# A change to a kernel

A Trainium2 kernel in raw Bass. Each change is traced through the code before it is run; then its result is given, and at the end why.

## The inputs

The reference program's inputs, by name, type and shape:

~~~text
x: float32 [2, 256, 512]
ctx_4096: float32 [2, 512, 512]
L0_attn_norm_w: float32 [512]
L0_attn_in_proj_w: float32 [18560, 512]
L0_attn_conv_w: float32 [10240, 4]
L0_attn_conv_b: float32 [10240]
L0_attn_dt_bias: float32 [128]
L0_attn_A_log: float32 [128]
L0_attn_Dp: float32 [128]
L0_attn_gnorm_w: float32 [8192]
L0_attn_out_proj_w: float32 [512, 8192]
L0_xattn_Wq: float32 [512, 512]
L0_xattn_Wk: float32 [512, 128]
L0_xattn_Wv: float32 [512, 128]
L0_xattn_Wo: float32 [512, 512]
L0_ffn_gate_w: float32 [513, 3]
L0_ffn_gate_b: float32 [3]
L0_ffn_w1: float32 [3, 512, 512]
L0_ffn_b1: float32 [3, 512]
L0_ffn_w2: float32 [3, 512, 512]
L0_ffn_b2: float32 [3, 512]
~~~

## The kernel

This version passes the check below. Parts that the changes do not touch are left out, as marked.

~~~python
from contextlib import ExitStack
import concourse.bass as bass
from concourse import mybir
ALU = mybir.AluOpType
ACT = mybir.ActivationFunctionType
AX = mybir.AxisListType
F32 = mybir.dt.float32
BF16 = mybir.dt.bfloat16
F32R = mybir.dt.float32r
P = 128
NB, SEQ, D = 2, 256, 512
T = NB * SEQ
TT = T // P
KD = D // P
HEADS, HD, GROUPS, NST = 128, 64, 8, 128
DIN = HEADS * HD
TILES = DIN // P
U = TILES // GROUPS
HG = HEADS // GROUPS
KC = 4
GCH = DIN // GROUPS
EPS = 1e-5
EB = SEQ
CS = 512
# ... lines 25 to 27 left out
KVW = KVH * AD
SCALE = AD ** -0.5
NE = 3
VIS = int(SEQ * 0.3)
# ... lines 32 to 37 stand in the diff
        x_acc = ctx.enter_context(nc.sbuf_tensor("x_acc", [P, TT, D], F32))
        early = EarlyInputs(nc, ctx)
        ssm_block(nc, A, x_acc, early)
        attention_ffn_block(nc, A, x_acc, early)
class EarlyInputs:
    def __init__(self, nc, ctx):
        self.space = ctx.enter_context(nc.sbuf_tensor("early_space", [P, HG * T], F32))
        self.loaded = ctx.enter_context(nc.semaphore("early_loaded"))
        at = 0
        def place(width):
            nonlocal at
            part = self.space[:, at:at + KD * width].rearrange("p (k o) -> p k o", k=KD)
            at += KD * width
            return part
        self.ctxT, self.wk, self.wv, self.wq = place(CT), place(KVW), place(KVW), place(D)
def ssm_block(nc, A, x_acc, early):
    acs_rows = nc.dram_tensor("acs_rows", [HEADS, T], F32).ap()
    exp_acs = nc.dram_tensor("exp_acs", [HEADS, NB, P], F32).ap()
    with ExitStack() as ctx:
        def sb(name, shape, dt=F32):
            return ctx.enter_context(nc.sbuf_tensor(name, shape, dt))
        def sem(name):
            return ctx.enter_context(nc.semaphore(name))
        def bank(name):
            return ctx.enter_context(nc.psum_tensor(name, [P, 512], F32))
        proj_ps = [bank("proj_ps0"), bank("proj_ps1")]
        tr_ps = bank("tr_ps")
        y_ps = bank("y_ps")
# ... lines 66 to 68 left out
        ones = sb("ones", [P, P])
        norm_w = sb("norm_w", [P, KD])
        conv_w = sb("conv_w", [P, TILES + 2 * GROUPS, KC])
        conv_b = sb("conv_b", [P, TILES + 2 * GROUPS])
        d_skip = sb("d_skip", [P, TILES])
        gnorm = sb("gnorm", [P, TILES])
        dt_bias = sb("dt_bias", [P, 1])
        a_log = sb("a_log", [P, 1])
        h_hi = sb("h_hi", [P, KD, T], F32R)
# ... lines 78 to 84 stand in the diff
        wo_raw = sb("wo_raw", [P, 2, 2, D])
        wo_hi = sb("wo_hi", [P, 2, D], F32R)
        wo_lo = sb("wo_lo", [P, 2, D], F32R)
        off_mat = sb("off_mat", [P, 2, 2, NB, P])
        bT = sb("bT", [P, T])
        cT = sb("cT", [P, T])
        cb = sb("cb", [P, T])
        cb_off = sb("cb_off", [P, NB, P])
        m_mat = sb("m_mat", [P, HG, T])
        conv_acc = sb("conv_acc", [P, 2, T])
        hid = sb("hid", [P, 2, T])
        gate = sb("gate", [P, 2, T])
        hc = sb("hc", [P, 2, TT, P])
        hcd = sb("hcd", [P, 2, NB, P])
        y_tmp = sb("y_tmp", [P, 2, T])
        y_hi = sb("y_hi", [P, 2, T], F32R)
        y_lo = sb("y_lo", [P, 2, T], F32R)
        sq = sb("sq", [P, T])
        sq_sum = sb("sq_sum", [P, T])
        mean_sq = sb("mean_sq", [P, TT])
        rstd_g = sb("rstd_g", [P, TT])
        minus_half = sb("minus_half", [P, 8])
# ... lines 107 to 122 left out
        dtT = m_mat[:, 11, :]
        acs = m_mat[:, 12, :]
        decT = m_mat[:, 14, 0:NB * P]
        eT = m_mat[:, 14, NB * P:2 * NB * P]
        aT = m_mat[:, 15, :]
        sq_junk = y_tmp[:, 0, :]
        w_dt = gate[:, 0, :].rearrange("p (k o) -> p k o", k=KD)
        hT = [conv_acc[:, 0, :], conv_acc[:, 1, :], hid[:, 0, :], hid[:, 1, :]]
        x_tok = wo_raw[:].rearrange("p a b d -> p (a b) d")
# ... lines 132 to 138 stand in the diff
        pe_step = sem("pe_step")
        proj_ready = sem("proj_ready"); exp_done = sem("exp_done")
        tap_done = sem("tap_done"); conv_step = sem("conv_step"); conv_done = sem("conv_done")
        hid_ready = sem("hid_ready"); gate_done = sem("gate_done")
        tr_ready = sem("tr_ready"); hc_done = sem("hc_done"); hcd_done = sem("hcd_done")
        cb_ready = sem("cb_ready"); cb_done = sem("cb_done"); m_done = sem("m_done")
        y_ready = sem("y_ready"); within_done = sem("within_done")
        y_hi_done = sem("y_hi_done"); y_lo_done = sem("y_lo_done"); gated = sem("gated"); sq_done = sem("sq_done")
        squared = sem("squared"); wo_hi_done = sem("wo_hi_done"); wo_lo_done = sem("wo_lo_done"); ss_ready = sem("ss_ready"); ms_done = sem("ms_done")
        rstd_ready = sem("rstd_ready"); out_step = sem("out_step"); out_ready = sem("out_ready"); out_added = sem("out_added")
        block = ctx.enter_context(nc.Block())
        HV = 2 * PAIRS
        def hid_half(u):
            return 2 + 2 * u
        def gate_half(u):
            return 3 + 2 * u
        @block.sync
        def _(sp):
# ... lines 157 to 183 left out
            sp.wait_ge(vec_step, V["acs"])
# ... lines 185 to 188 left out
            sp.wait_ge(vec_step, V["start"])
# ... lines 190 to 195 left out
            def refill_w(g, j):
                sp.wait_ge(w_lo_done, HV * g + 2 * (j - WR) + 2)
                load_w(g, j)
            def refill_wo(g, q):
                sp.wait_ge(wo_lo_done, U * g + 2 * (q - 2) + 2)
                load_wo(g, q)
            def refill_tile(g, u, last):
                sp.wait_ge(y_ready, U * g + u + 1)
                if not last or u < U - 2:
# ... lines 205 to 232 stand in the diff
            nc.gpsimd.memset(minus_half[:], -0.5).then_inc(pool_step, 1)
# ... lines 234 to 301 stand in the diff
        def _(act):
            act.wait_ge(s_x, 16)
            for t in range(TT):
# ... lines 305 to 310 left out
            act.wait_ge(vec_step, V["u"])
            nc.scalar.activation(dt_abs, dt_u, ACT.Abs).then_inc(act_step, 1)
            act.wait_ge(act_step, 6)
            nc.scalar.activation(dt_e, dt_abs, ACT.Exp, scale=-1.0).then_inc(act_step, 1)
            act.wait_ge(vec_step, V["acs"])
            for b in range(NB):
                last = acs[:, b * EB + P - 1:b * EB + P]
                nc.scalar.activation(decT[:, b * P:(b + 1) * P], acs[:, b * EB:b * EB + P], ACT.Exp, bias=last,
                                     scale=-1.0).then_inc(act_step, 1)
            nc.scalar.activation(eT.rearrange("p (b t) -> p b t", b=NB),
                                 acs.rearrange("p (b t) -> p b t", b=NB)[:, :, P:2 * P], ACT.Exp).then_inc(act_step, 1)
            act.wait_ge(s_chan, 4 * 16)
# ... lines 323 to 327 left out
            def split_hi(g, n):
                j = n // 2
                act.wait_ge(w_loaded[j % WR], 16 * (PAIRS // WR * g + j // WR + 1))
                act.wait_ge(proj_ready, HV * g + n + 1)
                nc.scalar.copy(w_hi[:, n % WR].rearrange("p k o -> p (k o)"),
                               w_raw[:, j % WR, n % 2].rearrange("p k o -> p (k o)")).then_inc(w_hi_done, 1)
            def tap(g, n, col, ps):
                act.wait_ge(proj_ready, HV * g + (hid_half(n - 2) if n >= 2 else n) + 1 + WR)
                act.wait_ge(hid_ready, (U + 2) * g + max(n - 1, 0) + 1)
                nc.scalar.activation(conv_acc[:, n % 2, :], ps[:], ACT.Identity, bias=conv_b[:, col],
                                     scale=conv_w[:, col, KC - 1]).then_inc(tap_done, 1)
            def tap_b(g):
                tap(g, 0, bass.ds(TILES + g, 1), proj_ps[0])
            def tap_c(g):
                tap(g, 1, bass.ds(TILES + GROUPS + g, 1), proj_ps[1])
            def tap_hid(g, u):
                tap(g, 2 + u, bass.ds(g * U + u, 1), proj_ps[0])
# ... lines 345 to 347 left out
            def silu_bc(g, n):
                silu(g, n, bT[:] if n == 0 else cT[:])
            def silu_hid(g, u):
                silu(g, 2 + u, hid[:, u % 2, :])
            def silu_gate(g, u):
                act.wait_ge(proj_ready, HV * g + gate_half(u) + 1 + WR)
                nc.scalar.activation(gate[:, u % 2, :], proj_ps[1][:], ACT.Silu).then_inc(gate_done, 1)
            def scale_wo(g, u):
                if u % 2 == 0:
                    act.wait_ge(wo_loaded[u // 2 % 2], 16 * (2 * g + u // 4 + 1))
                if u >= 2:
                    act.wait_ge(out_step, (U - 1) * g + u - 1)
                nc.scalar.activation(wo_hi[:, u % 2, :], wo_raw[:, u // 2 % 2, u % 2, :], ACT.Copy,
                                     scale=gnorm[:, bass.ds(g * U + u, 1)]).then_inc(wo_hi_done, 1)
            def high_y(g, u):
                act.wait_ge(gated, U * g + u + 1)
                if u >= 2:
                    act.wait_ge(out_step, (U - 1) * g + u - 1)
                nc.scalar.copy(y_hi[:, u % 2, :], y_tmp[:, u % 2, :]).then_inc(y_hi_done, 1)
            def square(g, u):
                act.wait_ge(gated, U * g + u + 1)
# ... lines 369 to 378 stand in the diff
                                     ).then_inc(exp_done, 1)
# ... lines 380 to 447 stand in the diff
            def step(ins, name=None, wait=True):
                n[0] += 1
                ins.then_inc(vec_step, 1)
                if name:
                    assert V[name] == n[0], (name, n[0])
                if wait:
                    dve.wait_ge(vec_step, n[0])
            step(nc.vector.memset(ones[:], 1.0))
# ... lines 456 to 478 left out
            step(nc.vector.scalar_tensor_tensor(dtT, dt_u, 0.0, dt_s, ALU.max, ALU.add), "dtT")
            dve.wait_ge(act_step, 5)
            step(nc.vector.tensor_scalar(a_neg[:], a_exp[:], -1.0, None, ALU.mult))
            step(nc.vector.tensor_scalar(aT, dtT, a_neg[:], None, ALU.mult))
            for c in range(TT):
                step(nc.vector.tensor_tensor_scan(acs[:, c * P:(c + 1) * P], ones[:], aT[:, c * P:(c + 1) * P],
                                                  0.0, ALU.mult, ALU.add), "acs" if c == TT - 1 else None)
            dve.wait_ge(pe_step, E["dt_tr"])
            step(nc.vector.tensor_copy(dt_tok[:], tr_ps[:].rearrange("p (c h) -> p c h", c=TT)))
# ... lines 488 to 494 stand in the diff
            nc.vector.memset(lead[:, 6:7], 0.0).then_inc(proj_ready, WR)
            nc.vector.memset(lead[:, 7:8], 0.0).then_inc(sq_done, 1)
            for k in range(KD):
                dve.wait_ge(h_split, k + 1)
                nc.vector.tensor_tensor(h_lo[:, k, :], hT[k], h_hi[:, k, :].bitcast(F32), ALU.subtract
                                        ).then_inc(h_low, 1)
            def split_lo(g, n):
                dve.wait_ge(w_hi_done, HV * g + n + 1)
                nc.vector.tensor_tensor(w_lo[:, n % WR].rearrange("p k o -> p (k o)"),
                                        w_raw[:, n // 2 % WR, n % 2].rearrange("p k o -> p (k o)"),
                                        w_hi[:, n % WR].rearrange("p k o -> p (k o)").bitcast(F32), ALU.subtract
                                        ).then_inc(w_lo_done, 1)
# ... lines 507 to 521 left out
            def conv_bc(g, n, between=None):
                conv(g, n, bass.ds(TILES + GROUPS * n + g, 1), proj_ps[n], between)
            def conv_hid(g, u, between=None):
                conv(g, 2 + u, bass.ds(g * U + u, 1), proj_ps[0], between)
            def to_tokens(g, u):
                dve.wait_ge(tr_ready, U * g + u + 1)
                nc.vector.tensor_tensor(
                    hc[:, u % 2].rearrange("p c (h d) -> p c h d", h=2),
# ... lines 530 to 535 stand in the diff
            def within(g, u):
                dve.wait_ge(y_ready, U * g + u + 1)
                if u >= 2:
                    dve.wait_ge(y_lo_done, U * g + u - 1 + 1)
                    dve.wait_ge(squared, U * g + u - 1)
                nc.vector.scalar_tensor_tensor(y_tmp[:, u % 2, :], hid[:, u % 2, :],
                                               d_skip[:, bass.ds(g * U + u, 1)], y_ps[:], ALU.mult, ALU.add
                                               ).then_inc(within_done, 1)
            def low_wo(g, u):
                dve.wait_ge(wo_hi_done, U * g + u + 1)
                nc.vector.scalar_tensor_tensor(wo_lo[:, u % 2, :], wo_raw[:, u // 2 % 2, u % 2, :],
                                               gnorm[:, bass.ds(g * U + u, 1)], wo_hi[:, u % 2, :].bitcast(F32),
                                               ALU.mult, ALU.subtract).then_inc(wo_lo_done, 1)
            def odd_dif(g, u):
                dve.wait_ge(row_loaded[u], 16 * g + 16)
                row = m_mat[:, 2 * u + 1, :].rearrange("p (c t) -> p c t", c=TT)
# ... lines 552 to 629 stand in the diff
            for t in range(TT):
                step(nc.vector.bn_aggr(mv[:, t, :], bn6[:, t, :]), wait=t == TT - 1)
            step(nc.vector.tensor_scalar(ss[:], mv[:, :, 1], EPS, None, ALU.add), "var")
            dve.wait_ge(pool_step, 3)
            for t in range(TT):
                step(nc.vector.tensor_scalar(x_acc[:, t, :], x_acc[:, t, :], mv[:, t, 0:1], rs[:, t:t + 1],
                                             ALU.subtract, ALU.mult), "ln" if t == TT - 1 else None, wait=False)
        @block.tensor
        def _(pe):
            pe.wait_ge(vec_step, V["xn"])
            pe.wait_ge(s_const, 5 * 16)
            for k in range(KD):
                if k >= 2:
                    pe.wait_ge(vec_step, V["hT%d" % (k - 2)])
# ... lines 644 to 647 left out
            pe.wait_ge(vec_step, V["hT%d" % (KD - 1)])
# ... lines 649 to 664 left out
            pe.wait_ge(vec_step, V["start"])
            pe.wait_ge(h_low, KD)
            pe.wait_ge(s_chan, 4 * 16)
            def project(g, n, ks=range(KD)):
                ps = proj_ps[n % 2]
                if 0 in ks:
                    pe.wait_ge(w_lo_done, HV * g + n + 1)
                    if n == 0:
                        pe.wait_ge(conv_done, (U + 2) * g + 1)
                    elif n == 1:
                        pe.wait_ge(gate_done, U * g + 1)
                    elif n == 3:
                        pe.wait_ge(conv_done, (U + 2) * g + 2 + 1)
                    elif n % 2:
                        pe.wait_ge(gate_done, U * g + (n - 3) // 2 + 1)
# ... lines 680 to 682 left out
                for k in ks:
                    for i, (w, h) in enumerate(((w_hi, h_hi), (w_hi, h_lo), (w_lo, h_hi))):
                        ins = nc.tensor.matmul(ps[:], w[:, n % WR, k, :], h[:, k, :], start=k == 0 and i == 0,
# ... lines 686 to 708 stand in the diff
                    ins = nc.tensor.transpose(tr_ps[:, cols], hid[:, u % 2, cols], ident[:])
                ins.then_inc(tr_ready, 1)
            def within(g, u):
                if u == 0:
                    pe.wait_ge(cb_done, 2 * g + 1)
                else:
                    pe.wait_ge(within_done, U * g + u)
                pe.wait_ge(hc_done, U * g + u + 1)
                pe.wait_ge(m_done, HG * g + 2 * u + 2)
                pe.wait_ge(off_mat_done, U * g + u + 1)
                pe.wait_ge(hcd_done, U * g + u + 1)
                for c in range(TT):
                    cols = slice(c * P, (c + 1) * P)
# ... lines 722 to 731 left out
            def out_proj(g, u):
                pe.wait_ge(wo_lo_done, U * g + u + 1)
                pe.wait_ge(y_lo_done, U * g + u + 1 + 1)
                for t in range(TT):
                    if u == 0:
                        pe.wait_ge(out_added, TT * g + t + 1)
                    for i, (y, w) in enumerate(((y_hi, wo_hi), (y_hi, wo_lo), (y_lo, wo_hi))):
                        ins = nc.tensor.matmul(out_ps[t][:], y[:, u % 2, t * P:(t + 1) * P], w[:, u % 2, :],
                                               start=u == 0 and i == 0, stop=u == U - 1 and i == 2)
                    if u == U - 1:
                        ins.then_inc(out_ready, 1)
# ... lines 743 to 784 stand in the diff
    TERMS = ((0, 0), (0, 1), (1, 0), (1, 1), (0, 2), (2, 0))
    ROWS = len(TERMS) * AD
    with ExitStack() as ctx:
        def sb(name, shape, dt=F32):
            return ctx.enter_context(nc.sbuf_tensor(name, shape, dt))
        def sem(name):
            return ctx.enter_context(nc.semaphore(name))
# ... lines 792 to 794 left out
        odd_ps = ctx.enter_context(nc.psum_tensor("odd_ps", [P, 512], F32))
# ... lines 796 to 810 left out
        first = sb("first", [P, P])
# ... lines 812 to 834 left out
        minus_half = sb("minus_halfb", [P, 8])
# ... lines 836 to 919 left out
        def _(pool):
# ... lines 921 to 926 left out
            def split_max(kv):
# ... lines 928 to 931 left out
                at = 5 * kv
# ... lines 933 to 953 left out
        def _(act):
# ... lines 955 to 971 left out
            def exps(kv, n):
                act.wait_ge(sc_ready, 8 * kv + n + 1)
                nc.scalar.activation(probs[:, n % 2, :], sc_ps[n % 2][:].rearrange("p a k -> p (a k)"), ACT.Exp
                                     ).then_inc(probs_done, 1)
# ... lines 976 to 1006 left out
        def _(dve):
# ... lines 1008 to 1016 left out
            for b in range(NB):
                cols = slice(b * CS, (b + 1) * CS)
# ... lines 1019 to 1083 left out
            def layernorm(n, done):
                at = 9 * n
# ... lines 1086 to 1112 left out
            sums = odd_ps[:, 0:2 * NB].rearrange("p (b s) -> p b s", b=NB)
# ... lines 1114 to 1164 left out
        def _(pe):
# ... lines 1166 to 1227 left out
            def values(kv, s, n):
# ... lines 1229 to 1233 left out
                for h in range(REP):
                    at = h * SEQ
# ... lines 1236 to 1343 left out
V = {"ms": 2, "xn": 6, "x2": 7, "hT0": 8, "hT1": 9, "hT2": 10, "hT3": 11, "u": 12, "dtT": 26, "acs": 32,
     "start": 35, "var": 44, "ln": 48}
S = {"eT": 10}
# ... lines 1347 to 1408 left out
~~~

## The check

Each version is built for the chip and then run in the instruction-level simulator with its race detector on. The run must end, and the outputs must be finite and agree with the reference within bounds. A version can fail by a data race, a semaphore race, a deadlock, NaN or inf, wrong values, a read of memory that it has not written, or a refusal by the build. The simulator fills memory that was never written with NaN and refuses most reads of bytes that still belong to an earlier tile. The race detector takes semaphore waits and drains, with what follows from them, as order. Queue order serves between TensorE's matmuls and transposes, except in the row-tile case below; on another engine it does not order a compute instruction's write after an earlier compute instruction's read, whatever the distance. It also counts as data races, when nothing orders them, two engines on one PSUM bank and 32-partition quadrant, reads included; two matmuls from different row tiles of one tiling mode into one bank and quadrant; and two Pool instructions in which different Q7 cores both read or both write the same 16 partitions, the cores being counted from each operand's start partition. A wait on an engine's compute instruction covers its earlier compute instructions. Most reads of SBUF or PSUM bytes last written under another tensor's name are refused, padding included.

## Change 1, to the kernel above

~~~diff
--- before.py
+++ after.py
@@ -32,6 +32,19 @@
 SEL_B = 35
 RING = 3
 PAIRS = U + 1
+SLOTS = PAIRS
+ABS_AT = {5: (0,), 6: (1,), 7: (2,), 8: (3, 4), 1: (5,), 2: (6,), 3: (7,)}
+ODD_AT = {4: (0,), 5: (1,), 6: (2,), 7: (3, 4), 0: (5,), 1: (6,), 2: (7,)}
+EXP_AT = {0: (0, 1, 2, 3), 4: (4, 5, 6, 7)}
+class Slot:
+    def __init__(self, s, g, before=None, new=True):
+        self.s, self.g, self.before, self.new = s, g, before, new
+    def tile(self, k):
+        u = self.s - k
+        if u >= 0:
+            return (self.g, u) if self.new and u < U else None
+        u += SLOTS
+        return (self.before, u) if self.before is not None and u < U else None
 WR = 3
 def decoder_program(nc, A):
     with ExitStack() as ctx:
@@ -78,7 +91,7 @@
         h_lo = sb("h_lo", [P, KD, T], F32R)
         dt_tok = sb("dt_tok", [P, TT, HEADS])
         acs_tok = sb("acs_tok", [P, TT, HEADS])
-        dec_tok = sb("dec_tok", [P, NB, HEADS])
+        dtd_tok = sb("dtd_tok", [P, NB, HEADS])
         w_raw = sb("w_raw", [P, WR, 2, KD, P])
         w_hi = sb("w_hi", [P, WR, KD, P], F32R)
         w_lo = sb("w_lo", [P, WR, KD, P], F32R)
@@ -132,7 +145,7 @@
         h_split = sem("h_split"); h_low = sem("h_low"); s_const = sem("s_const"); s_chan = sem("s_chan"); s_x = sem("s_x"); s_wdt = sem("s_wdt")
         w_loaded = [sem(f"w_loaded{i}") for i in range(WR)]
         w_hi_done = sem("w_hi_done"); w_lo_done = sem("w_lo_done")
-        row_loaded = [sem(f"row_loaded{u}") for u in range(U)]; dif_even = sem("dif_even"); dif_odd = sem("dif_odd"); abs_done = sem("abs_done")
+        row_loaded = [sem(f"row_loaded{u}") for u in range(U)]; dif_odd = sem("dif_odd"); abs_done = sem("abs_done")
         e_loaded = [sem(f"e_loaded{i}") for i in range(2)]; off_mat_done = sem("off_mat_done"); wo_loaded = [sem(f"wo_loaded{i}") for i in range(2)]
         scratch_out = sem("scratch_out");
         act_step = sem("act_step"); vec_step = sem("vec_step"); pool_step = sem("pool_step")
@@ -205,28 +218,32 @@
                     load_e(g + (u + 2) // U, (u + 2) % U)
                 if not last:
                     load_rows(g + 1, u)
+            def slot(at, last=False):
+                s, g = at.s, at.g
+                if s + 4 < PAIRS:
+                    refill_w(g, s + 4)
+                elif not last:
+                    refill_w(g + 1, s + 4 - PAIRS)
+                if s in (4, 6):
+                    refill_wo(g, s // 2)
+                elif s == 8 and not last:
+                    refill_wo(g + 1, 0)
+                elif s == 1 and at.before is not None:
+                    refill_wo(g, 1)
+                if at.tile(3):
+                    refill_tile(*at.tile(3), last)
             refill_w(0, 3)
-            def group(g, last):
-                refill_w(g, 4)
-                refill_w(g, 5)
-                for u in range(U - 1):
-                    if u < 3:
-                        refill_w(g, u + 6)
-                    elif not last:
-                        refill_w(g + 1, u - 3)
-                    if u in (1, 3):
-                        refill_wo(g, 2 + u // 2)
-                    elif u == 5 and not last:
-                        refill_wo(g + 1, 0)
-                    refill_tile(g, u, last)
-                if not last:
-                    refill_tile(g, U - 1, last)
-                    refill_wo(g + 1, 1)
+            for s in range(3):
+                slot(Slot(s, 0))
             with sp.Fori(0, GROUPS - 1) as g:
-                group(g, False)
+                for s in range(3, SLOTS):
+                    slot(Slot(s, g))
+                for s in range(3):
+                    slot(Slot(s, g + 1, g))
             for name, dst in (("wk", early.wk), ("ctxT", early.ctxT), ("wv", early.wv), ("wq", early.wq)):
                 sp.dma_start(dst, A[name]).then_inc(early.loaded, 16)
-            group(GROUPS - 1, True)
+            for s in range(3, SLOTS):
+                slot(Slot(s, GROUPS - 1), True)
             sp.wait_ge(vec_step, V["ln"])
         @block.gpsimd
         def _(pool):
@@ -234,68 +251,55 @@
             pool.wait_ge(pool_step, 1)
             pool.wait_ge(vec_step, V["ms"])
             nc.gpsimd.tensor_tensor(rs[:], ss[:], minus_half[:, 0:TT], ALU.pow).then_inc(pool_step, 1)
-            def even_dif(g, u):
-                pool.wait_ge(row_loaded[u], 16 * g + 16)
-                row = m_mat[:, 2 * u, :].rearrange("p (c t) -> p c t", c=TT)
-                nc.gpsimd.tensor_tensor(row, row, acs_tok[:, :, bass.ds(g * HG + 2 * u, 1)].to_broadcast([P, TT, P]),
-                                        ALU.subtract).then_inc(dif_even, 1)
-            pool.wait_ge(vec_step, V["start"])
-            for u in range(4):
-                even_dif(0, u)
-            def group(g, last):
-                def off_matrix(u):
-                    pool.wait_ge(e_loaded[u % 2], 16 * (U // 2 * g + u // 2 + 1))
-                    if u == 0:
-                        pool.wait_ge(cb_done, 2 * g + 2)
-                    nc.gpsimd.tensor_tensor(off_mat[:, u % 2], off_mat[:, u % 2],
-                                            cb_off[:].unsqueeze(1).to_broadcast([P, 2, NB, P]), ALU.mult
-                                            ).then_inc(off_mat_done, 1)
-                def decay(u):
-                    pool.wait_ge(hc_done, U * g + u + 1)
-                    for hh in range(2):
-                        ins = nc.gpsimd.tensor_tensor(
-                            hcd[:, u % 2, :, hh * HD:(hh + 1) * HD], hc[:, u % 2, 0:TT:2, hh * HD:(hh + 1) * HD],
-                            dec_tok[:, :, bass.ds(g * HG + 2 * u + hh, 1)].to_broadcast([P, NB, HD]), ALU.mult)
-                    ins.then_inc(hcd_done, 1)
-                def gated_y(u):
-                    pool.wait_ge(within_done, U * g + u + 1)
-                    pool.wait_ge(gate_done, U * g + u + 1 + 1)
-                    nc.gpsimd.tensor_tensor(y_tmp[:, u % 2, :], y_tmp[:, u % 2, :], gate[:, u % 2, :],
-                                            ALU.mult).then_inc(gated, 1)
-                def low_y(u):
-                    pool.wait_ge(y_hi_done, U * g + u + 1)
-                    nc.gpsimd.tensor_tensor(y_lo[:, u % 2, :], y_tmp[:, u % 2, :], y_hi[:, u % 2, :].bitcast(F32),
-                                            ALU.subtract).then_inc(y_lo_done, 1)
-                def add_sq(u):
-                    pool.wait_ge(squared, U * g + u + 1)
-                    if u:
-                        pool.wait_ge(sq_done, U * g + u + 1)
-                        nc.gpsimd.tensor_tensor(sq_sum[:], sq_sum[:], sq[:], ALU.add).then_inc(sq_done, 1)
-                    else:
-                        nc.gpsimd.tensor_tensor(sq_sum[:].rearrange("p (c t) -> p c t", c=TT),
-                                                sq[:].rearrange("p (c t) -> p c t", c=TT),
-                                                ones[:].unsqueeze(1).to_broadcast([P, TT, P]), ALU.mult
-                                                ).then_inc(sq_done, 1)
-                for u in range(U):
-                    decay(u)
-                    if u:
-                        gated_y(u - 1)
-                        low_y(u - 1)
-                    off_matrix(u)
-                    if u:
-                        add_sq(u - 1)
-                    if u < U // 2:
-                        even_dif(g, u + U // 2)
-                    elif not last:
-                        even_dif(g + 1, u - U // 2)
-                gated_y(U - 1)
-                low_y(U - 1)
-                add_sq(U - 1)
-                pool.wait_ge(ms_done, g + 1 + 1)
-                nc.gpsimd.tensor_tensor(rstd_g[:], mean_sq[:], minus_half[:, 0:TT], ALU.pow).then_inc(rstd_ready, 1)
+            def off_matrix(g, u):
+                pool.wait_ge(e_loaded[u % 2], 16 * (U // 2 * g + u // 2 + 1))
+                if u == 0:
+                    pool.wait_ge(cb_done, 2 * g + 2)
+                nc.gpsimd.tensor_tensor(off_mat[:, u % 2], off_mat[:, u % 2],
+                                        cb_off[:].unsqueeze(1).to_broadcast([P, 2, NB, P]), ALU.mult
+                                        ).then_inc(off_mat_done, 1)
+            def gated_y(g, u):
+                pool.wait_ge(within_done, U * g + u + 1)
+                pool.wait_ge(gate_done, U * g + u + 1 + 1)
+                nc.gpsimd.tensor_tensor(y_tmp[:, u % 2, :], y_tmp[:, u % 2, :], gate[:, u % 2, :],
+                                        ALU.mult).then_inc(gated, 1)
+            def low_y(g, u):
+                pool.wait_ge(y_hi_done, U * g + u + 1)
+                nc.gpsimd.tensor_tensor(y_lo[:, u % 2, :], y_tmp[:, u % 2, :], y_hi[:, u % 2, :].bitcast(F32),
+                                        ALU.subtract).then_inc(y_lo_done, 1)
+            def add_sq(g, u):
+                pool.wait_ge(squared, U * g + u + 1)
+                if u:
+                    pool.wait_ge(sq_done, U * g + u + 1)
+                    nc.gpsimd.tensor_tensor(sq_sum[:], sq_sum[:], sq[:], ALU.add).then_inc(sq_done, 1)
+                else:
+                    nc.gpsimd.tensor_tensor(sq_sum[:].rearrange("p (c t) -> p c t", c=TT),
+                                            sq[:].rearrange("p (c t) -> p c t", c=TT),
+                                            ones[:].unsqueeze(1).to_broadcast([P, TT, P]), ALU.mult
+                                            ).then_inc(sq_done, 1)
+            def slot(at):
+                if at.tile(3):
+                    gated_y(*at.tile(3))
+                if at.tile(2):
+                    off_matrix(*at.tile(2))
+                if at.tile(3):
+                    low_y(*at.tile(3))
+                    add_sq(*at.tile(3))
+                if at.s == 2 and at.before is not None:
+                    pool.wait_ge(ms_done, at.before + 1 + 1)
+                    nc.gpsimd.tensor_tensor(rstd_g[:], mean_sq[:], minus_half[:, 0:TT], ALU.pow
+                                            ).then_inc(rstd_ready, 1)
+            for s in range(3):
+                slot(Slot(s, 0))
             with pool.Fori(0, GROUPS - 1) as g:
-                group(g, False)
-            group(GROUPS - 1, True)
+                for s in range(3, SLOTS):
+                    slot(Slot(s, g))
+                for s in range(3):
+                    slot(Slot(s, g + 1, g))
+            for s in range(3, SLOTS):
+                slot(Slot(s, GROUPS - 1))
+            for s in range(3):
+                slot(Slot(s, GROUPS, GROUPS - 1, False))
             pool.wait_ge(vec_step, V["var"])
             nc.gpsimd.tensor_tensor(rs[:], ss[:], minus_half[:, 0:TT], ALU.pow).then_inc(pool_step, 1)
         @block.scalar
@@ -369,10 +373,13 @@
                 act.wait_ge(sq_done, U * g + u + 1)
                 nc.scalar.activation(sq[:], y_tmp[:, u % 2, :], ACT.Square).then_inc(squared, 1)
             def magnitudes(g, u):
-                act.wait_ge(dif_even, U * g + u + 1)
+                act.wait_ge(row_loaded[u], 16 * g + 16)
+                for c in range(TT):
+                    cols = slice(c * P, (c + 1) * P)
+                    nc.scalar.activation(m_mat[:, 2 * u, cols], m_mat[:, 2 * u, cols], ACT.Abs, scale=-1.0,
+                                         bias=acs_tok[:, c, bass.ds(g * HG + 2 * u, 1)])
                 act.wait_ge(dif_odd, U * g + u + 1)
-                nc.scalar.activation(m_mat[:, 2 * u:2 * u + 2, :], m_mat[:, 2 * u:2 * u + 2, :], ACT.Abs
-                                     ).then_inc(abs_done, 1)
+                nc.scalar.activation(m_mat[:, 2 * u + 1, :], m_mat[:, 2 * u + 1, :], ACT.Abs).then_inc(abs_done, 1)
             def exps(g, u):
                 act.wait_ge(abs_done, U * g + u + 1)
                 nc.scalar.activation(m_mat[:, 2 * u:2 * u + 2, :], m_mat[:, 2 * u:2 * u + 2, :], ACT.Exp, scale=-1.0
@@ -380,68 +387,61 @@
             act.wait_ge(vec_step, V["start"])
             for n in range(WR):
                 split_hi(0, n)
-            for u in range(3):
+            def slot(at, early_rows=False, last=False):
+                s, g = at.s, at.g
+                one, three = at.tile(1), at.tile(3)
+                if at.new and s == 0:
+                    tap_b(g)
+                elif one:
+                    tap_hid(*one)
+                if at.new and not (last and 2 * s + 3 >= HV):
+                    split_hi(g, 2 * s + 3)
+                if at.new and s == 1:
+                    silu_bc(g, 1)
+                if three:
+                    high_y(*three)
+                    scale_wo(*three)
+                if at.new and s == 0:
+                    tap_c(g)
+                elif one:
+                    silu_gate(*one)
+                if at.new and not (last and 2 * s + 4 >= HV):
+                    split_hi(g, 2 * s + 4)
+                if at.new and s == 0:
+                    silu_bc(g, 0)
+                elif one:
+                    silu_hid(*one)
+                if three:
+                    square(*three)
+                if at.new:
+                    for u in ABS_AT.get(s, ()):
+                        if s < 4:
+                            magnitudes(g, u)
+                        elif not last:
+                            magnitudes(g + 1, u)
+                    if not early_rows:
+                        for u in EXP_AT.get(s, ()):
+                            exps(g, u)
+            slot(Slot(0, 0), True)
+            for u in range(2):
                 magnitudes(0, u)
-            exps(0, 0)
-            exps(0, 1)
-            tap_b(0)
-            split_hi(0, 3)
-            tap_c(0)
-            split_hi(0, 4)
-            silu_bc(0, 0)
-            tap_hid(0, 0)
-            split_hi(0, 5)
-            silu_bc(0, 1)
-            silu_gate(0, 0)
-            silu_hid(0, 0)
-            split_hi(0, 6)
-            def group(g, last):
-                for u in range(U - 1):
-                    if u:
-                        high_y(g, u - 1)
-                    tap_hid(g, u + 1)
-                    if 2 * u + 7 < HV or not last:
-                        split_hi(g, 2 * u + 7)
-                    scale_wo(g, u)
-                    silu_gate(g, u + 1)
-                    if 2 * u + 8 < HV or not last:
-                        split_hi(g, 2 * u + 8)
-                    silu_hid(g, u + 1)
-                    if u:
-                        square(g, u - 1)
-                    if u < 5:
-                        magnitudes(g, u + 3)
-                    elif not last:
-                        magnitudes(g + 1, u - 5)
-                    if u % 2:
-                        exps(g, u + 1)
-                        exps(g, u + 2)
-                high_y(g, U - 2)
-                if not last:
-                    tap_b(g + 1)
-                    split_hi(g, HV + 3)
-                scale_wo(g, U - 1)
-                if not last:
-                    tap_c(g + 1)
-                    split_hi(g, HV + 4)
-                square(g, U - 2)
-                if not last:
-                    silu_bc(g + 1, 0)
-                    magnitudes(g + 1, 2)
-                    exps(g + 1, 0)
-                    exps(g + 1, 1)
-                high_y(g, U - 1)
-                square(g, U - 1)
-                if not last:
-                    tap_hid(g + 1, 0)
-                    split_hi(g, HV + 5)
-                    silu_bc(g + 1, 1)
-                    silu_gate(g + 1, 0)
-                    silu_hid(g + 1, 0)
-                    split_hi(g, HV + 6)
+            for u in range(2):
+                exps(0, u)
+            for u in range(2, 5):
+                magnitudes(0, u)
+            slot(Slot(1, 0))
+            for u in range(2, 4):
+                exps(0, u)
+            slot(Slot(2, 0))
             with act.Fori(0, GROUPS - 1) as g:
-                group(g, False)
-            group(GROUPS - 1, True)
+                for s in range(3, SLOTS):
+                    slot(Slot(s, g))
+                for s in range(3):
+                    slot(Slot(s, g + 1, g))
+            for s in range(3, SLOTS):
+                slot(Slot(s, GROUPS - 1), last=True)
+            for s in range(3):
+                slot(Slot(s, GROUPS, GROUPS - 1, False))
         @block.vector
         def _(dve):
             n = [0]
@@ -488,7 +488,8 @@
             dve.wait_ge(pe_step, E["acs_tr"])
             step(nc.vector.tensor_copy(acs_tok[:], out_ps[0][:].rearrange("p (c h) -> p c h", c=TT)))
             dve.wait_ge(pe_step, E["dec_tr"])
-            step(nc.vector.tensor_copy(dec_tok[:], y_ps[:, 0:NB * P].rearrange("p (b h) -> p b h", b=NB)), "start")
+            step(nc.vector.tensor_tensor(dtd_tok[:], y_ps[:, 0:NB * P].rearrange("p (b h) -> p b h", b=NB),
+                                         dt_tok[:, 0:TT:2, :], ALU.mult), "start")
             nc.vector.memset(rstd_g[:], 0.0).then_inc(out_added, TT)
             for k, s in enumerate((conv_done, ms_done, y_lo_done)):
                 nc.vector.memset(lead[:, k:k + 1], 0.0).then_inc(s, 1)
@@ -530,6 +531,11 @@
                     tr_ps[:].rearrange("p (c h d) -> p c h d", c=TT, h=2),
                     dt_tok[:, :, bass.ds(g * HG + 2 * u, 2)].unsqueeze(3).to_broadcast([P, TT, 2, HD]),
                     ALU.mult).then_inc(hc_done, 1)
+                nc.vector.tensor_tensor(
+                    hcd[:, u % 2].rearrange("p b (h d) -> p b h d", h=2),
+                    tr_ps[:].rearrange("p (c h d) -> p c h d", c=TT, h=2)[:, 0:TT:2],
+                    dtd_tok[:, :, bass.ds(g * HG + 2 * u, 2)].unsqueeze(3).to_broadcast([P, NB, 2, HD]),
+                    ALU.mult).then_inc(hcd_done, 1)
             def mix_head(g, h):
                 dve.wait_ge(exp_done, U * g + h // 2 + 1)
                 nc.vector.tensor_tensor(m_mat[:, h, :], m_mat[:, h, :], cb[:], ALU.mult).then_inc(m_done, 1)
@@ -552,78 +558,83 @@
                 nc.vector.tensor_tensor(row, row,
                                         acs_tok[:, :, bass.ds(g * HG + 2 * u + 1, 1)].to_broadcast([P, TT, P]),
                                         ALU.subtract).then_inc(dif_odd, 1)
-            for first in range(WR):
-                split_lo(0, first)
-            for u in range(U // 2):
-                odd_dif(0, u)
-            dve.wait_ge(s_chan, 4 * 16)
-            conv_bc(0, 0)
-            split_lo(0, 3)
-            conv_bc(0, 1)
-            split_lo(0, 4)
-            conv_hid(0, 0)
-            split_lo(0, 5)
-            split_lo(0, 6)
             def pair_terms(g):
                 dve.wait_ge(cb_ready, 2 * g + 1)
                 nc.vector.tensor_tensor(cb[:].rearrange("p (c t) -> p c t", c=TT),
                                         y_ps[:].rearrange("p (c t) -> p c t", c=TT),
                                         causal[:].unsqueeze(1).to_broadcast([P, TT, P]), ALU.mult
                                         ).then_inc(cb_done, 1)
+            def off_terms(g):
                 dve.wait_ge(cb_ready, 2 * g + 2)
-                nc.vector.tensor_copy(cb_off[:], tr_ps[:, 0:NB * P].rearrange("p (b t) -> p b t", b=NB)
+                nc.vector.tensor_copy(cb_off[:], tr_ps[:, NB * P:2 * NB * P].rearrange("p (b t) -> p b t", b=NB)
                                       ).then_inc(cb_done, 1)
-                to_tokens(g, 0)
-                dve.wait_ge(cb_done, 2 * g + 1)
-            pair_terms(0)
-            def group(g, last):
-                for u in range(U - 1):
-                    if u:
-                        within(g, u - 1)
-                    mix_head(g, 2 * u)
-                    mix_head(g, 2 * u + 1)
-                    conv_hid(g, u + 1)
-                    if 2 * u + 7 < HV or not last:
-                        split_lo(g, 2 * u + 7)
-                    if 2 * u + 8 < HV or not last:
-                        split_lo(g, 2 * u + 8)
-                    low_wo(g, u)
-                    to_tokens(g, u + 1)
-                    if u < U // 2:
-                        odd_dif(g, u + U // 2)
-                    elif not last:
-                        odd_dif(g + 1, u - U // 2)
-                within(g, U - 2)
-                mix_head(g, HG - 2)
-                mix_head(g, HG - 1)
-                if not last:
-                    conv_bc(g + 1, 0)
-                    split_lo(g, HV + 3)
-                low_wo(g, U - 1)
-                if not last:
-                    conv_bc(g + 1, 1)
-                    split_lo(g, HV + 4)
-                    odd_dif(g + 1, U // 2 - 1)
-                within(g, U - 1)
-                if not last:
-                    conv_hid(g + 1, 0)
+            def mean(g):
                 dve.wait_ge(ss_ready, g + 1)
                 nc.vector.tensor_scalar(mean_sq[:], tr_ps[:, 0:TT], 1.0 / GCH, EPS, ALU.mult, ALU.add
                                         ).then_inc(ms_done, 1)
-                if not last:
-                    split_lo(g, HV + 5)
+            def add_out(g):
                 dve.wait_ge(rstd_ready, g + 1)
                 for t in range(TT):
                     dve.wait_ge(out_ready, TT * g + t + 1)
                     dve.wait_ge(out_added, TT * g + t + 1)
                     nc.vector.scalar_tensor_tensor(x_acc[:, t, :], out_ps[t][:], rstd_g[:, t:t + 1], x_acc[:, t, :],
                                                    ALU.mult, ALU.add).then_inc(out_added, 1)
-                if not last:
-                    split_lo(g, HV + 6)
-                    pair_terms(g + 1)
+            def slot(at, last=False):
+                s, g = at.s, at.g
+                one, two, three = at.tile(1), at.tile(2), at.tile(3)
+                if three:
+                    within(*three)
+                if at.new and s == 2:
+                    pair_terms(g)
+                    dve.wait_ge(cb_done, 2 * g + 1)
+                if two:
+                    mix_head(two[0], 2 * two[1])
+                    mix_head(two[0], 2 * two[1] + 1)
+                if at.new and s == 2:
+                    off_terms(g)
+                if s == 2 and at.before is not None:
+                    mean(at.before)
+                if at.new and s == 0:
+                    conv_bc(g, 0)
+                elif one:
+                    conv_hid(*one)
+                if at.new and not (last and 2 * s + 3 >= HV):
+                    split_lo(g, 2 * s + 3)
+                if at.new and s == 0:
+                    conv_bc(g, 1)
+                if at.new and not (last and 2 * s + 4 >= HV):
+                    split_lo(g, 2 * s + 4)
+                if three:
+                    low_wo(*three)
+                if one:
+                    to_tokens(*one)
+                if s == 2 and at.before is not None:
+                    add_out(at.before)
+                if at.new:
+                    for u in ODD_AT.get(s, ()):
+                        if s < 4:
+                            odd_dif(g, u)
+                        elif not last:
+                            odd_dif(g + 1, u)
+            for first in range(WR):
+                split_lo(0, first)
+            dve.wait_ge(s_chan, 4 * 16)
+            odd_dif(0, 0)
+            odd_dif(0, 1)
+            slot(Slot(0, 0))
+            for u in range(2, 5):
+                odd_dif(0, u)
+            slot(Slot(1, 0))
+            slot(Slot(2, 0))
             with dve.Fori(0, GROUPS - 1) as g:
-                group(g, False)
-            group(GROUPS - 1, True)
+                for s in range(3, SLOTS):
+                    slot(Slot(s, g))
+                for s in range(3):
+                    slot(Slot(s, g + 1, g))
+            for s in range(3, SLOTS):
+                slot(Slot(s, GROUPS - 1), True)
+            for s in range(3):
+                slot(Slot(s, GROUPS, GROUPS - 1, False))
             dve.wait_ge(out_added, TT * (GROUPS + 1))
             for t in range(TT):
                 step(nc.vector.bn_stats(bn6[:, t, :], x_acc[:, t, :]), wait=t == TT - 1)
@@ -686,23 +697,30 @@
                                                stop=k == KD - 1 and i == 2)
                 if KD - 1 in ks:
                     ins.then_inc(proj_ready, 1)
-            def cbs(g):
+            def pair_products(g, before):
                 pe.wait_ge(hid_ready, (U + 2) * g + 2 + 1)
+                if before is not None:
+                    pe.wait_ge(within_done, U * before + U)
                 for c in range(TT):
                     cols = slice(c * P, (c + 1) * P)
                     ins = nc.tensor.matmul(y_ps[:, cols], bT[:, cols], cT[:, cols], start=True, stop=True)
                 ins.then_inc(cb_ready, 1)
-                pe.wait_ge(ms_done, g + 1)
+            def off_products(g):
+                pe.wait_ge(hcd_done, U * g + 1)
                 for b in range(NB):
                     early_s, late_t = slice(b * EB, b * EB + P), slice(b * EB + P, (b + 1) * EB)
-                    ins = nc.tensor.matmul(tr_ps[:, b * P:(b + 1) * P], bT[:, early_s], cT[:, late_t],
+                    ins = nc.tensor.matmul(tr_ps[:, (NB + b) * P:(NB + b + 1) * P], bT[:, early_s], cT[:, late_t],
                                            start=True, stop=True)
                 ins.then_inc(cb_ready, 1)
-            def transposes(g, u):
-                if u == 0:
+            def transposes(g, u, before):
+                if u:
+                    pe.wait_ge(hcd_done, U * g + u)
+                elif before is not None:
+                    pe.wait_ge(hcd_done, U * before + U)
+                if u == 1:
                     pe.wait_ge(cb_done, 2 * g + 2)
-                else:
-                    pe.wait_ge(hc_done, U * g + u)
+                    if before is not None:
+                        pe.wait_ge(ms_done, before + 1 + 1)
                 pe.wait_ge(hid_ready, (U + 2) * g + 3 + u + 1)
                 for c in range(TT):
                     cols = slice(c * P, (c + 1) * P)
@@ -743,42 +761,41 @@
                 if u < U - 1:
                     ins.then_inc(out_step, 1)
             def sums(g):
-                pe.wait_ge(hc_done, U * g + U)
+                pe.wait_ge(hcd_done, U * g + U)
                 pe.wait_ge(sq_done, U * g + U + 1)
                 for t in range(TT):
                     ins = nc.tensor.matmul(tr_ps[:, t:t + 1], sq_sum[:, t * P:(t + 1) * P], ones[:, 0:1],
                                            start=True, stop=True)
                 ins.then_inc(ss_ready, 1)
-            project(0, 0)
-            project(0, 1)
-            project(0, hid_half(0))
-            project(0, gate_half(0))
-            cbs(0)
-            transposes(0, 0)
-            def group(g, last):
-                for u in range(U - 1):
-                    project(g, hid_half(u + 1))
-                    project(g, gate_half(u + 1))
-                    if u:
-                        out_proj(g, u - 1)
-                    transposes(g, u + 1)
-                    within(g, u)
-                if not last:
-                    project(g + 1, 0)
-                    project(g + 1, 1)
-                out_proj(g, U - 2)
-                within(g, U - 1)
-                if not last:
-                    project(g + 1, hid_half(0))
-                    project(g + 1, gate_half(0))
-                sums(g)
-                out_proj(g, U - 1)
-                if not last:
-                    cbs(g + 1)
-                    transposes(g + 1, 0)
+            def slot(at):
+                s, g = at.s, at.g
+                if at.new:
+                    project(g, 2 * s)
+                    if s == 2:
+                        off_products(g)
+                if s == 2 and at.before is not None:
+                    sums(at.before)
+                if at.new:
+                    project(g, 2 * s + 1)
+                if at.tile(4):
+                    out_proj(*at.tile(4))
+                if at.tile(1):
+                    transposes(*at.tile(1), at.before)
+                if at.new and s == 1:
+                    pair_products(g, at.before)
+                if at.tile(2):
+                    within(*at.tile(2))
+            for s in range(3):
+                slot(Slot(s, 0))
             with pe.Fori(0, GROUPS - 1) as g:
-                group(g, False)
-            group(GROUPS - 1, True)
+                for s in range(3, SLOTS):
+                    slot(Slot(s, g))
+                for s in range(3):
+                    slot(Slot(s, g + 1, g))
+            for s in range(3, SLOTS):
+                slot(Slot(s, GROUPS - 1))
+            for s in range(3):
+                slot(Slot(s, GROUPS, GROUPS - 1, False))
 def attention_ffn_block(nc, A, x_acc, early):
     k_parts_d = nc.dram_tensor("k_parts_d", [3, KVW, CT], BF16).ap()
     q_parts_d = nc.dram_tensor("q_parts_d", [3, D, T], BF16).ap()
~~~

### Trace

1. Hunks in order.
 - Header: SLOTS = PAIRS = 9, tables ABS_AT, ODD_AT and EXP_AT, class Slot.
 - `dec_tok` becomes `dtd_tok`, same shape. Semaphore `dif_even` is gone.
 - sync: refills go by slot.
 - gpsimd: `even_dif` and `decay` go. `gated_y`, `off_matrix`, `low_y`, `add_sq` and the rstd pow go by slot.
 - scalar: `magnitudes` takes the even rows as Abs(acs - row), and a slot schedule with a special start.
 - vector: `dtd_tok` product, `hcd` written in `to_tokens`, `pair_terms` split from `off_terms`, `cb_off` read from tr_ps columns 256:512, slot schedule.
 - tensor: `pair_products`, `off_products` into tr_ps 256:512, new waits in `transposes` and `sums`, slot schedule.

2. Slot arithmetic. U=8, HV=18. `tile(1)`: s=0 gives u=-1, then 8, so None; s=1..8 gives 0..7. `tile(3)`: s=0 gives (before,6), s=1 gives (before,7), s=2 gives 8, so None, and s=3..8 gives 0..5. `tile(2)`: s=0 gives (before,7). `tile(4)`: s=0,1,2 give 5,6,7 of before. Each tile is met once per stage. The tail Slot(s, 8, 7, False) yields only group 7. Closed.

3. Operands. `dtd_tok` is y_ps (PSUM) times dt_tok[:, 0:TT:2, :] (SBUF), both [P,2,128]; one PSUM input, so legal by the Trainium skill's PSUM page. The `hcd` product has one PSUM input too, and dt_tok was written earlier under its own name. The Abs bias `acs_tok[:, c, bass.ds(...)]` is a [P,1] F32 column. Values: |-row + acs| equals the former |row - acs|, and hc times dec equals tr times dt·dec. No refusal is seen.

4. hid reuse. silu_hid(s-1) follows conv_hid(s-1), which on DVE follows `within(*three)` for u=s-3, the last reader of the same half. At s=1 within(before,7) comes first and hid[0]'s reader, u=6, went at s=0. The silu body is left out, so its exact wait is not visible; the DVE order at least supports it.

5. y_ps. `pair_products` waits `within_done, U * before + U`, which DVE gives at s=1 (u=7). PE within(before,7) went at s=0. Then PE within(g,0) waits `cb_done, 2 * g + 1`. That count closes it.

6. Startup on DVE, run by hand for dif_odd. The code is split_lo 0..2; `odd_dif(0, 0)`; `odd_dif(0, 1)`; `slot(Slot(0, 0))`; then `for u in range(2, 5): odd_dif(0, u)`. Does slot 0 itself issue an odd_dif? Its end has `if at.new: for u in ODD_AT.get(s, ())`, ODD_AT[0] is (5,), and `if s < 4: odd_dif(g, u)`. There is no early_rows argument on this engine. So the order is u = 0, 1, 5, 2, 3, 4, then 6 at slot 1 and 7 at slot 2. dif_odd reaches 3 after u=5, and 4 only after u=2.

7. ACT in the same stretch: slot(Slot(0,0), True) does no magnitudes, since ABS_AT has no key 0. Then magnitudes(0,0), (0,1), exps(0,0), (0,1), then `for u in range(2, 5): magnitudes(0, u)`. magnitudes(0,2) does `act.wait_ge(dif_odd, U * g + u + 1)`, that is 3, then `nc.scalar.activation(m_mat[:, 2 * u + 1, :], ...)` on row 5 in place. The 3 is supplied by odd_dif(0,5), which writes row 11. odd_dif(0,2), which reads and writes row 5, is the fourth increment.

8. Does anything else order odd_dif(0,2) before that Abs? The other wait there is `row_loaded[u]`, which is the DMA. The exps wait on ACT's own abs_done. The earlier ACT wait in silu_bc(0,0) concerns a conv before odd_dif(0,2) on DVE. Nothing carries the fourth DVE increment to ACT. So two engines write row 5 unordered, on every schedule as far as waits go. magnitudes(0,3) waits 4 and touches row 7, written by the fifth increment: the same fault. magnitudes(0,4) waits 5, but row 9 comes with the sixth. magnitudes(0,5) waits 6, by which time all of 0..5 are done. Rows 5, 7 and 9 race in group 0.

9. Would a hang come earlier? ACT split_hi(0,3) waits proj_ready 4, which is seed 3 plus project 0. project 0 needs w_lo_done 1 from DVE's first split_lo, issued ahead of any odd_dif. DVE slot 0: conv_bc(0,0) after tap_b, split_lo(3) after split_hi(3), conv_bc(0,1) after tap_c, split_lo(4). ACT issues these before any magnitudes. odd_dif(0,5) needs row_loaded[5]; its first load is in omitted lines. No cycle is found in the printed lines.

10. Steady state of dif_odd: for the next group, ODD_AT gives 0 at s=4, 1 at 5, 2 at 6, 3 and 4 at 7, then 5, 6, 7 at 0, 1, 2. In order, so later groups count rightly. Only the start is out of order.

11. tr_ps at slot 2. PE: `off_products(g)` writes columns 256:512 and increments cb_ready; immediately `sums(at.before)` writes columns 0:4, waiting `hcd_done, U * g + U` and `sq_done, U * g + U + 1` for the old group. DVE's off_terms reads tr_ps 256:512 after `cb_ready, 2 * g + 2`. Does sums wait for that read? hcd_done is from slot 8; sq_done(before,7) comes from Pool slot 1 through ACT square(7) and DVE within(7) at slot 1. All precede off_terms, at DVE slot 2. `cb_done, 2 * g + 2` is waited for only in transposes(g,1), after sums. So a PE write and a DVE read share one bank and all quadrants, unordered. The Trainium skill's PSUM page says that a collision goes by bank and quadrant, disjoint columns included. This is a second race, met at Slot(2, 1, 0).

12. sq_sum and rstd: Pool pow waits `ms_done, at.before + 1 + 1`, given by mean(before) at DVE slot 2 before add_out's `rstd_ready` wait. Closed. hcd halves: to_tokens(g,u) rewrites hcd[u%2] at slot u+1; PE within(u-2) ran at slot u, and DVE's within(u-2), earlier in slot u+1, waited on its y_ready. Closed too.

13. Weighing. Two unordered pairs stand: ACT Abs against DVE odd_dif on m_mat rows 5, 7 and 9 at the start, and PE sums against DVE off_terms on bank tr_ps from the first group crossing. The first is met first and could also spoil values, but the detector sees the missing order whatever the timing. The forecast is a data race.

Verdict before the run: it fails with a data race (chance of passing: 3 in 100).

### Result

The version failed with a data race.

~~~text
RaceCondition: Single-core race (core 0)
READ(m_mat) without proper synchronization with prior op WRITE(m_mat) which is DVE instruction #60, but this READ is only synchronized with DVE instructions through #59.
Prior Instruction I-1780 : DVE TensorTensor wait:S[row_loaded2]>=16 out=[dt.float32@m_mat_set+2560:[[8192, 128], [1, 512]]] in=[dt.float32@m_mat_set+2560:[[8192, 128], [1, 512]], dt.float32@acs_tok_set+5:[[512, 128], [128, 4], [0, 128]]] op=AluOpType.subtract  update:S[dif_odd]++1
Current Instruction I-706 : ACT Activation wait:S[dif_odd]>=3 out=[dt.float32@m_mat_set+2560:[[8192, 128], [1, 512]]] in=[dt.float32@m_mat_set+2560:[[8192, 128], [1, 512]], 0, 1, 0] func=ActivationFunctionType.Abs  update:S[abs_done]++1
~~~

## Trying a fix

Steps 6 to 8 found this: the Abs I-706 at m_mat+2560, row 5, waits for dif_odd 3, which covers DVE #59; I-1780, DVE #60, is `odd_dif(0, 2)`. The odd rows must come in counting order. Step 11's unwaited `off_terms` read needs a wait before `sums`.

~~~diff
--- before.py
+++ after.py
@@ -621,8 +621,7 @@
             dve.wait_ge(s_chan, 4 * 16)
             odd_dif(0, 0)
-            odd_dif(0, 1)
+            for u in range(1, 5):
+                odd_dif(0, u)
             slot(Slot(0, 0))
-            for u in range(2, 5):
-                odd_dif(0, u)
             slot(Slot(1, 0))
             slot(Slot(2, 0))
@@ -775,4 +774,6 @@
                         off_products(g)
                 if s == 2 and at.before is not None:
+                    if at.new:
+                        pe.wait_ge(cb_done, 2 * g + 2)
                     sums(at.before)
                 if at.new:
~~~

`odd_dif` now runs 0 to 7 in order, so each count names its row. `sums` follows the `off_terms` read; the tail, which has no such read, skips the wait. On DVE `off_terms` precedes `mean`, so the new wait closes no cycle. The early differences need rows 3, 5, 7 and 9 before slot 0; their loads, in left-out lines, likely wait for nothing later. A hidden fault elsewhere is the main risk; a pass is likely. Chance of passing: 83 in 100.

The patched version passed the check.

The pass confirms that the patched order closes the reported race, that the added wait closes no cycle and that the guessed row loads arrive; it was not run on a chip. The patch cures the fault, giving up the late start of three `odd_dif` calls. The wait before `sums` orders a real pair by the printed waits, but no run tested it alone.

## Why change 1 failed

A wait for a count covers a tile only if that tile's increment, or that of a later compute instruction of the same engine, is among those counted, or something else orders that tile: the message says that the wait for 3 reaches only through DVE #59, one instruction short of `odd_dif(0, 2)`. Before the change DVE issued u = 0 to 3 at startup and the group loop went on in order. A chip could be harmed: the Trainium skill's architecture page calls unsynchronised access to one memory a real hazard, and ACT could take Abs of row 5 before the subtraction.

The trace in hindsight. The forecast was right, and steps 6 to 8 decided it.

Step 8's further races on rows 7 and 9 follow from the same count, though the run stopped at row 5. Step 11's second race, PE `sums` against DVE `off_terms` on the tr_ps bank, was reported by no run. It holds by the printed waits; the step's "only" is true of PE alone, since Pool's `off_matrix(g, 0)` also waits for `cb_done, 2 * g + 2`, but that comes after the `sq_done` that `sums` waits for. The patched version does not have it: `sums` there first waits for the `cb_done` that `off_terms` gives.

Step 4 leaned on the left-out `silu` body; the patched version's pass shows no race there. Step 9 leaned on the left-out first load of `row_loaded`; the reported read stands behind `dif_odd>=3`, whose third increment is `odd_dif(0, 5)`, so that load did arrive and no hang came first.

To carry over. When a schedule is reordered, list the actual issue order of every producer that increments a counting semaphore, the special start included, and check for each wait that the item it needs is among the increments it counts, or that something else orders that item.
